# A change to a kernel

A Trainium2 kernel in raw Bass. Each change is traced through the code before it is run; then its result is given, and at the end why.

## The inputs

From the reference program:

~~~python
kernel_name = 'mk_xattn_ffn_d1_seqx_r8_02c0a2'
~~~

The reference program's inputs, by name, type and shape:

~~~text
x: float32 [4, 256, 128]
ctx_512: float32 [4, 64, 64]
L0_xattn_Wk: float32 [128, 128]
L0_xattn_bk: float32 [128]
L0_xattn_Wq: float32 [128, 128]
L0_xattn_bq: float32 [128]
L0_xattn_Wv: float32 [128, 128]
L0_xattn_bv: float32 [128]
L0_xattn_Wck: float32 [64, 128]
L0_xattn_bck: float32 [128]
L0_xattn_Wcq: float32 [128, 128]
L0_xattn_bcq: float32 [128]
L0_xattn_Wcv: float32 [64, 128]
L0_xattn_bcv: float32 [128]
L0_xattn_Wp: float32 [128, 128]
L0_xattn_bp: float32 [128]
L0_ffn_Wr: float32 [128, 32]
L0_ffn_br: float32 [32]
L0_ffn_Wg_s: float32 [128, 64]
L0_ffn_bg_s: float32 [64]
L0_ffn_Wu_s: float32 [128, 64]
L0_ffn_bu_s: float32 [64]
L0_ffn_Wd_s: float32 [64, 128]
L0_ffn_bd_s: float32 [128]
L0_ffn_Wg: float32 [32, 128, 64]
L0_ffn_bg: float32 [32, 64]
L0_ffn_Wu: float32 [32, 128, 64]
L0_ffn_bu: float32 [32, 64]
L0_ffn_Wd: float32 [32, 64, 128]
L0_ffn_bd: float32 [32, 128]
~~~

## The kernel

This version passes the check below. Parts that the changes do not touch are left out, as marked.

~~~python
from contextlib import ExitStack
import concourse.bass as bass
from concourse import mybir
F32 = mybir.dt.float32
F32R = mybir.dt.float32r
BF16 = mybir.dt.bfloat16
ACT = mybir.ActivationFunctionType
ALU = mybir.AluOpType
AX = mybir.AxisListType
P = 128
BATCH, SEQ, C = 4, 256, 128
CTX, CTX_C = 64, 64
HEADS, D = 16, 8
GROUP = 4
GROUPS = HEADS // GROUP
STEPS = BATCH * GROUPS
TOKENS = BATCH * SEQ
CTX_KEYS = BATCH * CTX
TILES = TOKENS // P
CHUNK = 512
CHUNKS = TOKENS // CHUNK
PARTS = 3
QUERY_PARTS, KEY_PARTS = (0, 1, 0), (0, 0, 1)
NORM_GROUPS = ((0, 2), (2, 4), (4, 8))
SHIFT_ROW = PARTS * GROUP * D
ROWS = SHIFT_ROW + GROUP
PART = GROUP * D
RING = 4
EXPERTS, TOP, INNER = 32, 8, 64
SPREADS = 4
SPREAD_UNITS = 4
PAIRS = EXPERTS // 2
UNITS = PAIRS + 1
# ... lines 34 to 37 left out
BIAS_GATE, BIAS_UP = 0, UNITS
BIAS_Q, BIAS_K, BIAS_CQ, BIAS_CK = range(2 * UNITS, 2 * UNITS + 4)
BIAS_ROWS = 2 * UNITS + 4
ORDER = ((1, BIAS_K), (0, BIAS_Q), (2, BIAS_CQ))
LEAD = 6
LAST = 4
WORK = ([(u, c) for c in range(CHUNKS) for u in range(LEAD)]
# ... lines 45 to 48 left out
SLOTS = 6
ROUND_STEP = STEPS - SLOTS
LAST_USE = {u: max(n for n, e in enumerate(WORK) if e[0] == u) for u in range(UNITS)}
FIRST_USE = {u: min(n for n, e in enumerate(WORK) if e[0] == u) for u in range(UNITS)}
SPLIT_AT = {LAST_USE[u - SLOTS] + 4: u for u in range(SLOTS, UNITS)}
CHUNK_DONE = [max(n for n, e in enumerate(WORK) if e[1] == c) for c in range(CHUNKS)]
# ... lines 55 to 61 stand in the diff
            return (until or stack).enter_context(nc.sbuf_tensor(name, shape, dt))
        def sem(name):
            return stack.enter_context(nc.semaphore(name))
        psum = stack.enter_context(nc.psum_tensor("psum", [P, 8, CHUNK], F32))
        ident = sb("ident", [P, P])
# ... lines 67 to 74 left out
        w_qkv = sb("w_qkv", [P, 5, C])
        w_qkv_hi = sb("w_qkv_hi", [P, 5, C], F32R)
        w_qkv_lo = sb("w_qkv_lo", [P, 5, C], F32R)
        w_ctx = sb("w_ctx", [CTX_C, 2, C])
# ... lines 79 to 81 left out
        bias_rows = sb("bias_rows", [2 * UNITS, P])
        qkc_bias = sb("qkc_bias", [4, C])
        bias_cols = sb("bias_cols", [P, BIAS_ROWS])
        b_wide = sb("b_wide", [P, 3, C])
        b_r = sb("b_r", [P, EXPERTS])
        b_down = sb("b_down", [P, C])
# ... lines 88 to 97 left out
        xT_hi = sb("xT_hi", [P, TOKENS], F32R)
        xT_lo = sb("xT_lo", [P, TOKENS], F32R)
        ctxT = sb("ctxT", [CTX_C, BATCH, 2, CTX])
        value = sb("value", [P, TILES, HEADS, D + 1])
        cvalue = sb("cvalue", [P, BATCH, HEADS // 2, 32 + D + 1])
# ... lines 103 to 118 left out
        route = sb("route", [P, 2, 2, P])
        routeT = sb("routeT", [P, TOKENS], F32R)
        with ExitStack() as attention:
            queries = sb("queries", [P, 2, BATCH, 2, SEQ], F32R, until=attention)
            keys = sb("keys", [P, 2, TOKENS], F32R, until=attention)
# ... lines 124 to 138 left out
        in_small = sem("in_small")
# ... lines 140 to 143 left out
        in_w_cv = sem("in_w_cv")
        in_w_kq = sem("in_w_kq")
        in_w_cqv = sem("in_w_cqv")
        in_w_p = sem("in_w_p")
        in_wide = sem("in_wide")
        in_bp = sem("in_bp")
        in_router = sem("in_router")
        in_down_bias = sem("in_down_bias")
        in_ffn = [sem(f"in_ffn{k}") for k in range(SLOTS)]
        placed_k = [[sem(f"placed_k{k}_{g}") for g in range(GROUPS)] for k in range(2)]
        placed_q = [[sem(f"placed_q{k}_{g}") for g in range(GROUPS)] for k in range(2)]
        placed_ck = [sem(f"placed_ck{g}") for g in range(GROUPS)]
# ... lines 156 to 161 stand in the diff
        have_causal = sem("have_causal")
# ... lines 163 to 166 left out
        selected = sem("selected")
# ... lines 168 to 175 left out
        have_bias_cols = sem("have_bias_cols")
        have_ffn_bias = sem("have_ffn_bias")
# ... lines 178 to 180 left out
        qkc_split = sem("qkc_split")
        have_value = sem("have_value")
        have_cvalue = sem("have_cvalue")
# ... lines 184 to 187 left out
        out_zeroed = sem("out_zeroed")
        max_done = sem("max_done")
        normalized = sem("normalized")
        yT_split = sem("yT_split")
        x1_ready = sem("x1_ready")
        var2_ready = sem("var2_ready")
        x2_normed = sem("x2_normed")
        x2T_split = sem("x2T_split")
        w_r_split = sem("w_r_split")
        b_down_split = sem("b_down_split")
        logits_ready = sem("logits_ready")
# ... lines 199 to 209 left out
        qkc_rounded = sem("qkc_rounded")
# ... lines 211 to 225 left out
        t_bias = sem("t_bias")
        t_ffn_bias = sem("t_ffn_bias")
        t_ctx = sem("t_ctx")
        m_ck = sem("m_ck")
        m_cv = sem("m_cv")
        t_x = sem("t_x")
        m_qkc = sem("m_qkc")
# ... lines 233 to 250 left out
        def row(v):
            return v.rearrange("(o n) -> o n", o=1)
        def bank(n, cols=CHUNK):
            return psum[:, n, 0:cols]
        def tokens(b, tile=None):
# ... lines 256 to 263 stand in the diff
                tail_at.setdefault(4 * b + 6 + n, []).append((name, b))
            between_at[4 * b + 8] = [("norm", b)]
            late_at[4 * b + 11] = [("route_turn", b)]
# ... lines 267 to 288 left out
        def projected(b, n, half):
# ... lines 290 to 295 stand in the diff
            return hid_lo_done, VECTOR_LO.index(n) + 1
        def routed(n):
            return sum(u != SHARED for u, _ in WORK[:n])
        def rows_of(n):
            return slice(INNER if WORK[n][0] == SHARED else 0, P)
        HALF = CHUNK // 2
        HALVES = (slice(0, HALF), slice(HALF, CHUNK))
# ... lines 303 to 316 stand in the diff
            for part, half in enumerate(KEY_PARTS):
                eng.dma_start(ckey_rows[rows_of_part(part), g, :].bitcast(F32),
                              ckeys[PART * g:PART * (g + 1), half, :].bitcast(F32)).then_inc(placed_ck[g], 16)
        def key_block(i, j):
            b, g = divmod(i, GROUPS)
            return (key_blocks[0:ROWS, i % RING, j, :], key_rows[0:ROWS, b % 2, g, :].bitcast(F32),
                    head_mask[0:ROWS, j:j + 1])
        def ckey_block(g, j):
            return (ckey_blocks[0:ROWS, g, :, j, :],
# ... lines 326 to 333 stand in the diff
                if b >= 2:
                    i = 4 * (b - 2) + g
                    sp.wait_ge(v_blocks_set, 2 * i + 2)
                    sp.wait_ge(a_blocks_set, 2 * i + 2)
                    sp.wait_ge(m_st, 4 * i + 4)
                place_keys(sp, b, g)
                if g == 0:
                    sp.wait_ge(qkc_rounded, 3 * b + 3)
                    sp.wait_ge(qkc_split, 3 * b + 3)
                place_queries(sp, b, g)
        def load_unit(sp, u):
            slot = u % SLOTS
            if u >= SLOTS:
                sp.wait_ge(ffn_lo, u - SLOTS + 1)
# ... lines 348 to 358 left out
        def _(sp):
# ... lines 360 to 363 left out
            sp.dma_start(w_qkv[:, 1, :], w["Wk"]).then_inc(in_w_kq, 16)
            load_x(1)
            sp.dma_start(w_qkv[:, 0, :], w["Wq"]).then_inc(in_w_kq, 16)
            for name, r0 in (("bk", BIAS_K), ("bck", BIAS_CK)):
                sp.dma_start(qkc_bias[r0 - BIAS_Q:r0 - BIAS_Q + 1, :], row(w[name])).then_inc(in_k_bias, 16)
            sp.dma_start(w_qkv[:, 2, :], w["Wcq"]).then_inc(in_w_cqv, 16)
            sp.dma_start(w_qkv[:, 3, :], w["Wv"]).then_inc(in_w_cqv, 16)
            load_x(2)
# ... lines 372 to 398 stand in the diff
                sp.dma_start(out_t[:, first:end, :], result[:, first:end, :]).then_inc(stored, 16)
            sp.wait_ge(stored, 16 * 3)
        @block.gpsimd
        def _(pool):
            chained = [0]
            def chain(ins):
                chained[0] += 1
                ins.then_inc(g_chain, 1)
                pool.wait_ge(g_chain, chained[0])
            chain(pool.memset(ident[:, :], 0.0))
            pool.affine_select(out=ident[:, :], in_=ident[:, :], compare_op=ALU.not_equal, fill=1.0, base=0,
# ... lines 410 to 415 stand in the diff
                pool.tensor_tensor(rstd[:, lo:hi], var_eps[:, lo:hi], minus_half[:, 0:hi - lo],
# ... lines 417 to 419 left out
            pool.affine_select(out=causal[:, :, :], in_=causal[:, :, :], compare_op=ALU.is_ge, fill=MASKED, base=0,
                               pattern=[[0, GROUP], [-1, P]], channel_multiplier=1).then_inc(have_causal, 1)
            pool.wait_ge(x_normed, NORM_GROUPS[0][1])
            pool.memset(value[:, :, :, D:D + 1], 1.0).then_inc(zeroed, 1)
            pool.memset(ckey_rows[:, :, :].bitcast(F32), -1.0).then_inc(ckey_rows_set, 1)
            chain(pool.memset(cvalue[:, :, :, :], 0.0))
            first_rstd(1)
            pool.wait_ge(ck_rounded, 1)
# ... lines 428 to 445 stand in the diff
                ins.then_inc(have_x_bp, 1)
# ... lines 447 to 459 left out
            def split_unit(u):
                k = u % SLOTS
                pool.wait_ge(ffn_rounded, u + 1)
                ins = pool.tensor_tensor(w_ffn_lo[:, k, :, :], w_ffn[:, k, :, :], w_ffn_hi[:, k, :, :].bitcast(F32),
# ... lines 464 to 478 left out
            for i in range(STEPS):
                pool.wait_ge(exp_done, 4 * i + 2)
                for_k0 = probs[:, i % 2, 0:2, :].rearrange("p c (j q) -> p (c j) q", j=2)[:, :, 0:P]
                pool.affine_select(out=for_k0, in_=for_k0, compare_op=ALU.is_ge, fill=0.0, base=0,
                                   pattern=[[0, GROUP], [1, P]], channel_multiplier=-1).then_inc(selected, 1)
                pool.wait_ge(exp_done, 4 * i + 3)
                for_k1 = probs[:, i % 2, 2, :].rearrange("p (j q) -> p j q", j=GROUP)
                pool.affine_select(out=for_k1, in_=for_k1, compare_op=ALU.is_ge, fill=0.0, base=0,
                                   pattern=[[0, GROUP], [1, P]], channel_multiplier=-1).then_inc(selected, 1)
                if i >= 2:
# ... lines 489 to 499 stand in the diff
                    split_unit(i - ROUND_STEP)
# ... lines 501 to 515 left out
        def _(act):
            act.dma_start(ctx_sb[:, :, :], ctx.rearrange("(h a) k c -> (a k) h c", a=2)).then_inc(in_ctx, 16)
            act.dma_start(w_ctx[:, 0, :], w["Wck"]).then_inc(in_w_ck, 16)
            for name, r0 in (("bq", BIAS_Q), ("bcq", BIAS_CQ)):
                act.dma_start(qkc_bias[r0 - BIAS_Q:r0 - BIAS_Q + 1, :], row(w[name])).then_inc(in_q_bias, 16)
            def expand(i):
                b, g = divmod(i, GROUPS)
                if i == 0:
                    act.wait_ge(have_mask, 1)
                act.wait_ge(placed_k[b % 2][g], 48 * (b // 2 + 1))
                if i >= RING:
                    act.wait_ge(m_st, 4 * (i - RING) + 4)
                for j in (2, 3):
                    blocks, rows, mine = key_block(i, j)
                    act.activation(blocks, rows, ACT.Identity, scale=mine).then_inc(a_blocks_set, 1)
            def expand_ctx(g):
                act.wait_ge(placed_ck[g], 48)
                for j in (2, 3):
                    blocks, rows, mine = ckey_block(g, j)
                    act.activation(blocks, rows, ACT.Identity, scale=mine).then_inc(a_ckey_blocks_set, 1)
            def copy_hi(dst, src, done):
                act.copy(dst, src).then_inc(done, 1)
# ... lines 538 to 541 left out
            for n in (1, 0):
                ins = act.copy(w_qkv_hi[:, n, :], w_qkv[:, n, :])
            ins.then_inc(w_qkv_rounded, 1)
# ... lines 545 to 552 stand in the diff
                    act.wait_ge(have_bias_cols, 1)
# ... lines 554 to 569 stand in the diff
                act.wait_ge(t_max, i + 1)
                act.copy(query_rows[SHIFT_ROW:ROWS, b % 2, g, :, :],
                         psum[0:GROUP, B_MISC, :].rearrange("p (s n) -> p s n", s=2)).then_inc(shift_placed, 1)
# ... lines 573 to 579 left out
            def copy_out(i):
# ... lines 581 to 583 left out
                act.copy(o_sb[:, i % 2, :], bank(B_OUT)).then_inc(o_copied, 1)
            def round_unit(u):
                k = u % SLOTS
                act.wait_ge(in_ffn[k], 48 * (u // SLOTS + 1))
                if u >= SLOTS:
# ... lines 589 to 594 stand in the diff
                if name == "x2_turn":
                    act.wait_ge(t_x2, b + 1)
                    copy_hi(xT_hi[:, tokens(b)], bank(B_MISC, SEQ), x2T_rounded)
                if name == "route_turn":
                    act.wait_ge(t_route, b + 1)
                    act.copy(routeT[:, tokens(b)], bank(B_MISC, SEQ)).then_inc(routeT_ready, 1)
            def tail_rest(name, b):
                if name == "router":
                    act.wait_ge(logits_ready, b + 1)
                    act.activation(exp_neg[:, :, :], logits[:, :, :], ACT.Exp, scale=-1.0).then_inc(exp_neg_ready, 1)
            expand(1)
# ... lines 606 to 613 stand in the diff
                    shift(i + 1)
# ... lines 615 to 621 stand in the diff
                    copy_hi(w_r_hi[:, :], w_r[:, :], w_r_rounded)
                    act.wait_ge(in_down_bias, 48)
                    copy_hi(b_down_hi[:, :], b_down[:, :], b_down_rounded)
# ... lines 625 to 640 left out
            def left_over(n, slot):
# ... lines 642 to 645 left out
                name, b = v_beside.get((n, slot), ("", 0))
                if name == "router":
                    tail_rest(name, b)
            act.wait_ge(have_ffn_bias, 1)
            for k in range(2):
                for g in range(GROUPS):
                    act.wait_ge(placed_k[k][g], 96)
                    act.wait_ge(placed_q[k][g], 96)
            for g in range(GROUPS):
                act.wait_ge(placed_ck[g], 48)
            for n in range(ITEMS + 1):
                if n < ITEMS:
                    u, _ = WORK[n]
                    act.wait_ge(m_gate, n + 1)
# ... lines 660 to 665 left out
                    for part in (slice(0, CHUNK),) if n < LAST_ITEM else HALVES:
                        act.activation(gate[rows_of(n), n % 3, part], psum[of, B_GATE + n % 2, part], ACT.Silu,
                                       bias=bias_cols[of, BIAS_GATE + u:BIAS_GATE + u + 1]).then_inc(gate_done, 1)
# ... lines 669 to 693 left out
        def _(dve):
            chained = [0]
            def chain(ins):
                chained[0] += 1
                ins.then_inc(v_chain, 1)
                dve.wait_ge(v_chain, chained[0])
# ... lines 700 to 707 left out
            def lo_half(dst, src, hi, done):
                return dve.tensor_tensor(dst, src, hi.bitcast(F32), ALU.subtract).then_inc(done, 1)
# ... lines 710 to 712 left out
            def norm(k):
                dve.wait_ge(have_rstd, k + 1)
                for t in range(*NORM_GROUPS[k]):
                    dve.tensor_scalar(x1[:, t, :], x_sb[:, t, :], moments[:, t, 0:1], rstd[:, t:t + 1],
                                      ALU.subtract, ALU.mult).then_inc(x_normed, 1)
            def expand(i):
                b, g = divmod(i, GROUPS)
                dve.wait_ge(placed_k[b % 2][g], 48 * (b // 2 + 1))
                if i >= RING:
                    dve.wait_ge(m_st, 4 * (i - RING) + 4)
                for j in (0, 1):
                    blocks, rows, mine = key_block(i, j)
                    dve.tensor_scalar(blocks, rows, mine, None, ALU.mult).then_inc(v_blocks_set, 1)
            def expand_ctx(g):
                dve.wait_ge(placed_ck[g], 48)
                for j in (0, 1):
                    blocks, rows, mine = ckey_block(g, j)
                    dve.tensor_scalar(blocks, rows, mine, None, ALU.mult).then_inc(v_ckey_blocks_set, 1)
# ... lines 731 to 733 left out
            dve.memset(bank(B_OUT), 0.0).then_inc(out_zeroed, 1)
# ... lines 735 to 739 left out
            dve.tensor_tensor(head_mask[:, :], head_mask[:, :], ident[:, SHIFT_ROW:ROWS], ALU.add).then_inc(have_mask, 1)
# ... lines 741 to 747 left out
            def value_add(dst, src, which, done):
                dve.tensor_tensor(dst, src, which, ALU.add).then_inc(done, 1)
            def split_x(b):
                dve.wait_ge(xT_rounded, b + 1)
                lo_half(xT_lo[:, tokens(b)], bank(b % 2, SEQ), xT_hi[:, tokens(b)], xT_split)
# ... lines 753 to 759 stand in the diff
            def values(b):
                dve.wait_ge(m_v, b + 1)
                if b == 0:
                    dve.wait_ge(in_wide, 32)
                    dve.wait_ge(zeroed, 1)
                value_add(value[:, 2 * b:2 * b + 2, :, 0:D],
                          bank(B_VALUE, SEQ).rearrange("p (t h d) -> p t h d", t=2, h=HEADS),
                          b_wide[:, 0, :].rearrange("p (h d) -> p h d", h=HEADS).unsqueeze(1)
                          .to_broadcast([P, 2, HEADS, D]), have_value)
            split_x(0)
# ... lines 770 to 776 stand in the diff
            dve.wait_ge(ck_rounded, 1)
            dve.scalar_tensor_tensor(out=ckeys[:, 1, :], in0=bank(B_CK, CTX_KEYS),
# ... lines 779 to 806 stand in the diff
                    dve.wait_ge(t_max, i - 1)
                def tile_0():
                    dve.tensor_reduce(to[:, 0, :], bank(B_NAT0).rearrange("p (j k) -> p j k", j=GROUP),
                                      AX.X, ALU.max).then_inc(max_done, 1)
                def tile_1():
                    dve.tensor_reduce(to[:, 1, :],
                                      psum[:, B_NAT1:B_NAT1 + 2, :].rearrange("p k (j c) -> p j k c", j=GROUP),
                                      AX.XY, ALU.max).then_inc(max_done, 1)
                def context():
                    dve.tensor_reduce(to[:, 2:4, :],
                                      bank(B_NATC).rearrange("p (t j k) -> p t j k", t=2, j=GROUP),
                                      AX.X, ALU.max).then_inc(max_done, 1)
                dve.wait_ge(m_nat, 3 * i + 1)
                tile_0()
# ... lines 821 to 832 stand in the diff
                for name, b in between_at.get(i - 2, ()):
                    long_part(name, b)
                if outputs >= 0:
                    normalize(outputs)
                dve.wait_ge(m_nat, 3 * i + 3)
                tile_1()
            def normalize(i):
# ... lines 840 to 844 left out
                dve.tensor_tensor(o_norm[:, i % 2, :].rearrange("p (j d) -> p j d", d=D), turned[:, :, 0:D],
                                  r_den[:, :].unsqueeze(2).to_broadcast([P, 16, D]), ALU.mult)\
# ... lines 847 to 855 stand in the diff
                if name == "project":
                    dve.wait_ge(m_proj, b + 1)
                    dve.wait_ge(have_x_bp, b + 1)
                    dve.tensor_tensor(x1[:, mine, :], bank(B_MISC, SEQ).rearrange("p (t c) -> p t c", t=2),
                                      x_sb[:, mine, :], ALU.add).then_inc(x1_ready, 1)
# ... lines 861 to 869 left out
            def tail_rest(name, b):
                mine = slice(2 * b, 2 * b + 2)
# ... lines 872 to 883 left out
            def long_part(name, b):
                mine = slice(2 * b, 2 * b + 2)
                if name == "norm":
                    dve.wait_ge(have_rstd, len(NORM_GROUPS) + b + 1)
                    for t in range(2):
                        k = 2 * b + t
                        dve.tensor_scalar(x2_norm[:, t, :], x1[:, k, :], moments[:, k, 0:1], rstd[:, k:k + 1],
                                          ALU.subtract, ALU.mult).then_inc(x2_normed, 1)
                if name == "weights":
# ... lines 893 to 897 left out
                    chain(dve.tensor_tensor(affinity[:, :, :], affinity[:, :, :],
                                            r_top[:, :].unsqueeze(2).to_broadcast([P, 2, EXPERTS]), ALU.mult))
# ... lines 900 to 923 stand in the diff
                if i + 2 < STEPS:
                    maxima(i + 2, i - 2)
# ... lines 926 to 931 left out
                if ("router", (i - 10) // 4) in tail_at.get(i - 1, ()):
# ... lines 933 to 939 stand in the diff
                    lo_half(w_r_lo[:, :], w_r[:, :], w_r_hi[:, :], w_r_split)
# ... lines 941 to 960 left out
            def lower_half(n):
                dve.wait_ge(hid_rounded, n + 1)
                dve.wait_ge(m_down, n - 2)
                k, rows = n % 3, rows_of(n)
                lo_half(hid_lo[rows, k, :], hid[rows, k, :], hid_hi[rows, k, :], hid_lo_done)
            for n in range(ITEMS):
# ... lines 967 to 969 left out
                u, _ = WORK[n]
# ... lines 971 to 1014 left out
        def _(pe):
            misc_read = []
            def take_misc(reader, count):
                if misc_read:
                    pe.wait_ge(*misc_read.pop())
                if reader:
                    misc_read.append((reader, count))
            def product3(dst, w_hi, w_lo, x_hi, x_lo, start=True, stop=True):
                pe.matmul(dst, w_hi, x_hi, start=start, stop=False, skip_group_check=True)
                pe.matmul(dst, w_hi, x_lo, start=False, stop=False, skip_group_check=True)
                return pe.matmul(dst, w_lo, x_hi, start=False, stop=stop, skip_group_check=True)
# ... lines 1026 to 1031 left out
                ins.then_inc(t_x, 1)
            def project(b):
# ... lines 1034 to 1048 stand in the diff
                                   w_qkv_lo[:, 3, :])
                ins.then_inc(m_v, 1)
# ... lines 1051 to 1057 left out
            pe.wait_ge(in_w_ck, 16)
            pe.matmul(bank(B_CK, CTX_KEYS), w_ctx[:, 0, :], ctxT[:, :, 0, :], start=True,
# ... lines 1060 to 1078 stand in the diff
                if i:
# ... lines 1080 to 1086 stand in the diff
                pe.wait_ge(v_blocks_set, 2 * i + 2)
                pe.wait_ge(a_blocks_set, 2 * i + 2)
                pe.wait_ge(placed_q[b % 2][g], 48 * (b // 2 + 1))
                blocks = key_blocks[0:KR, i % RING, :, :]
# ... lines 1091 to 1098 left out
                    masked(bank(B_NAT1), 1, 0)
                    masked(bank(B_NAT1 + 1), 1, 1).then_inc(m_nat, 1)
# ... lines 1101 to 1110 stand in the diff
                                    ckey_blocks[0:KR, g, b, :, :], start=True, stop=True)
                ins.then_inc(m_nat, 1)
# ... lines 1113 to 1143 left out
            def attend_self(i):
                b, g = divmod(i, GROUPS)
# ... lines 1146 to 1152 stand in the diff
                              probs[:, i % 2, j // 2, SEQ * (j % 2):SEQ * (j % 2 + 1)], start=True, stop=False,
                              skip_group_check=True)
                pe.wait_ge(selected, 2 * i + 2)
# ... lines 1156 to 1166 left out
            def turn_out(i):
                pe.wait_ge(o_copied, i + 1)
                take_misc(normalized, i + 1)
                for n in range(4):
                    ins = pe.transpose(psum[:, B_MISC, P * n:P * (n + 1)], o_sb[:, i % 2, P * n:P * (n + 1)],
# ... lines 1172 to 1184 stand in the diff
                        ins = pe.transpose(psum[:, B_MISC, P * t:P * (t + 1)], y_nat[:, b % 2, t, :], ident[:, :])
                    ins.then_inc(t_y, 1)
                if name == "project":
                    pe.wait_ge(yT_split, b + 1)
                    pe.wait_ge(w_qkv_split, 3)
                    for t in range(2):
                        mine = slice(P * t, P * (t + 1))
# ... lines 1192 to 1199 left out
                if name == "router":
                    pe.wait_ge(x2T_split, b + 1)
# ... lines 1202 to 1206 left out
                if name == "route_turn":
                    pe.wait_ge(route_ready, b + 1)
# ... lines 1209 to 1220 stand in the diff
                if i + 1 < STEPS:
# ... lines 1222 to 1327 left out
~~~

## The check

Each version is built for the chip and then run in the instruction-level simulator with its race detector on. The run must end, and the outputs must be finite and agree with the reference within bounds. A version can fail by a data race, a semaphore race, a deadlock, NaN or inf, wrong values, a read of memory that it has not written, or a refusal by the build. The simulator fills memory that was never written with NaN and refuses most reads of bytes that still belong to an earlier tile.

## Change 1, to the kernel above

~~~diff
--- before.py
+++ after.py
@@ -55,7 +55,9 @@
 assert all(n < FIRST_USE[u] for n, u in SPLIT_AT.items()) and len(SPLIT_AT) == UNITS - SLOTS
 B_NAT0, B_NATC, B_NAT1, B_ST, B_OUT, B_MISC = 0, 1, 2, 4, 6, 7
 B_GATE, B_UP, B_WIDE = 0, 2, 4
-B_QKC, B_VALUE, B_CV, B_CK = 4, 7, 2, 3
+B_QKC, B_VALUE, B_BIAS, B_CK = 4, 7, 2, 3
+B_CV = B_OUT
+FIRST_BATCHES = 2
 def build(nc, x, ctx, w, out):
     with ExitStack() as stack:
         def sb(name, shape, dt=F32, until=None):
@@ -156,6 +158,9 @@
         stored = sem("stored")
         have_mask = sem("have_mask")
         rows_set = sem("rows_set")
+        bias_rows_set = sem("bias_rows_set")
+        b_down_set = sem("b_down_set")
+        pool_ckey_blocks_set = sem("pool_ckey_blocks_set")
         ckey_rows_set = sem("ckey_rows_set")
         zeroed = sem("zeroed")
         have_ident = sem("have_ident")
@@ -256,8 +261,10 @@
             lo = b * SEQ + (tile or 0) * P
             return slice(lo, lo + (SEQ if tile is None else P))
         TAIL = ("y_turn", "project", "x2_turn", "router")
-        tail_at = {2: [("ffn_bias", 0)]}
-        late_at = {}
+        LOOPED = {n: part for n, part in enumerate(
+            [("qkc", 3 * b + n) for b in range(FIRST_BATCHES, BATCH) for n in range(3)])}
+        tail_at = {n: [part] for n, part in LOOPED.items()}
+        late_at = {0: [("values", 2)], 1: [("values", 3)]}
         between_at = {}
         for b in range(BATCH - 1):
             for n, name in enumerate(TAIL):
@@ -290,6 +297,8 @@
             if n == 0:
                 return keys[:, half, tokens(b)]
             return queries[:, half, b, n - 1, :]
+        def product_bank(b, n):
+            return bank(B_QKC + n if b < FIRST_BATCHES else B_MISC, SEQ)
         def lo_done(n):
             if n in POOL_LO:
                 return pool_lo_done, POOL_LO.index(n) + 1
@@ -303,14 +312,16 @@
         block = stack.enter_context(nc.Block())
         def rows_of_part(part):
             return slice(part, SHIFT_ROW, PARTS)
-        def place_keys(eng, b, g):
+        def place_keys(eng, b, g, parts=range(PARTS)):
             mine = slice(PART * g, PART * (g + 1))
-            for part, half in enumerate(KEY_PARTS):
+            for part in parts:
+                half = KEY_PARTS[part]
                 eng.dma_start(key_rows[rows_of_part(part), b % 2, g, :].bitcast(F32),
                               keys[mine, half, tokens(b)].bitcast(F32)).then_inc(placed_k[b % 2][g], 16)
-        def place_queries(eng, b, g):
+        def place_queries(eng, b, g, parts=range(PARTS)):
             mine = slice(PART * g, PART * (g + 1))
-            for part, half in enumerate(QUERY_PARTS):
+            for part in parts:
+                half = QUERY_PARTS[part]
                 eng.dma_start(query_rows[rows_of_part(part), b % 2, g, :, :].bitcast(F32),
                               queries[mine, half, b, :, :].bitcast(F32)).then_inc(placed_q[b % 2][g], 16)
         def place_ctx_keys(eng, g):
@@ -326,8 +337,6 @@
                     ckey_rows[0:ROWS, g, :].rearrange("p (b k) -> p b k", b=BATCH).bitcast(F32),
                     head_mask[0:ROWS, j:j + 1])
         def place_batch(sp, b):
-            if b == 0:
-                sp.wait_ge(rows_set, 1)
             sp.wait_ge(qkc_rounded, 3 * b + 1)
             sp.wait_ge(qkc_split, 3 * b + 1)
             for g in range(GROUPS):
@@ -372,27 +381,35 @@
             sp.dma_start(w_ctx[:, 1, :], w["Wcv"]).then_inc(in_w_cv, 16)
             for n, name in enumerate(("bv", "bcv")):
                 sp.dma_start(b_wide[:, n, :], row(w[name]).to_broadcast([P, C])).then_inc(in_wide, 16)
-            place_batch(sp, 0)
-            place_batch(sp, 1)
-            sp.dma_start(b_wide[:, 2, :], row(w["bp"]).to_broadcast([P, C])).then_inc(in_bp, 16)
-            sp.dma_start(w_qkv[:, 4, :], w["Wp"]).then_inc(in_w_p, 16)
-            sp.wait_ge(zeroed, 4)
+            sp.wait_ge(bias_rows_set, 1)
             for name, r0 in (("bg", BIAS_GATE), ("bu", BIAS_UP)):
                 sp.dma_start(bias_rows[r0:r0 + PAIRS, :],
                               w[name].rearrange("(p e) i -> p (e i)", e=2)).then_inc(in_small, 16)
             sp.dma_start(bias_rows[PAIRS:PAIRS + 1, 0:INNER], row(w["bg_s"])).then_inc(in_small, 16)
             sp.dma_start(bias_rows[BIAS_UP + PAIRS:BIAS_UP + UNITS, INNER:P], row(w["bu_s"])).then_inc(in_small, 16)
+            sp.wait_ge(rows_set, 1)
+            sp.wait_ge(qkc_rounded, 1)
+            place_keys(sp, 0, 0, (0, 1))
+            sp.wait_ge(qkc_split, 1)
+            place_keys(sp, 0, 0, (2,))
+            sp.wait_ge(qkc_split, 3)
+            place_queries(sp, 0, 0, (1,))
+            for g in range(1, GROUPS):
+                place_queries(sp, 0, g)
+            place_batch(sp, 1)
+            sp.dma_start(w_qkv[:, 4, :], w["Wp"]).then_inc(in_w_p, 16)
             sp.dma_start(w_r[:, :], w["Wr"]).then_inc(in_router, 16)
-            sp.dma_start(b_r[:, :], row(w["br"]).to_broadcast([P, EXPERTS])).then_inc(in_router, 16)
-            sp.wait_ge(zeroed, 5)
+            sp.wait_ge(b_down_set, 1)
             sp.dma_start(b_down[0:EXPERTS, :], w["bd"]).then_inc(in_down_bias, 16)
             sp.dma_start(b_down[EXPERTS:2 * EXPERTS, :], w["bd"]).then_inc(in_down_bias, 16)
             sp.dma_start(b_down[2 * EXPERTS:2 * EXPERTS + 1, :], row(w["bd_s"])).then_inc(in_down_bias, 16)
-            for u in range(SLOTS):
+            sp.dma_start(b_wide[:, 2, :], row(w["bp"]).to_broadcast([P, C])).then_inc(in_bp, 16)
+            sp.dma_start(b_r[:, :], row(w["br"]).to_broadcast([P, EXPERTS])).then_inc(in_router, 16)
+            place_batch(sp, 2)
+            for u in range(SLOTS // 2):
                 load_unit(sp, u)
-            place_batch(sp, 2)
             place_batch(sp, 3)
-            for u in range(SLOTS, UNITS):
+            for u in range(SLOTS // 2, UNITS):
                 load_unit(sp, u)
             for n, (first, end) in enumerate(((0, 4), (4, 6), (6, 8))):
                 sp.wait_ge(result_ready, n + 1)
@@ -410,6 +427,8 @@
                                pattern=[[-1, P]], channel_multiplier=1).then_inc(have_ident, 1)
             chain(pool.memset(minus_half[:, :], -0.5))
             pool.memset(key_rows[:, :, :, :].bitcast(F32), -1.0).then_inc(rows_set, 1)
+            pool.memset(bias_rows[:, :], 0.0).then_inc(bias_rows_set, 1)
+            pool.memset(b_down[:, :], 0.0).then_inc(b_down_set, 1)
             def first_rstd(k):
                 lo, hi = NORM_GROUPS[k]
                 pool.wait_ge(var_ready, k + 1)
@@ -428,18 +447,27 @@
             pool.wait_ge(ck_split, 1)
             pool.wait_ge(ckey_rows_set, 1)
             place_ctx_keys(pool, 0)
+            pool.wait_ge(qkc_rounded, 1)
+            pool.wait_ge(qkc_split, 1)
+            place_keys(pool, 0, 1)
             first_rstd(2)
-            for g in range(1, GROUPS):
-                place_ctx_keys(pool, g)
+            place_ctx_keys(pool, 1)
+            place_keys(pool, 0, 2)
             pool.wait_ge(have_rstd, 3)
             pool.memset(cvalue[0:CTX, :, :, D:D + 1], 1.0).then_inc(zeroed, 1)
             pool.wait_ge(zeroed, 2)
             pool.memset(cvalue[CTX:P, :, :, 32 + D:32 + D + 1], 1.0).then_inc(zeroed, 1)
-            pool.wait_ge(zeroed, 3)
-            pool.memset(bias_rows[:, :], 0.0).then_inc(zeroed, 1)
-            pool.memset(b_down[:, :], 0.0).then_inc(zeroed, 1)
-            chain(pool.memset(route[:, :, :, :], 0.0))
-            pool.memset(route[:, :, :, 2 * EXPERTS:2 * EXPERTS + 1], 1.0).then_inc(zeroed, 1)
+            place_ctx_keys(pool, 2)
+            place_keys(pool, 0, 3)
+            place_ctx_keys(pool, 3)
+            def expand_ctx(g):
+                pool.wait_ge(placed_ck[g], 48)
+                for j in range(GROUP):
+                    blocks, rows, mine = ckey_block(g, j)
+                    pool.tensor_tensor(blocks, rows, mine.unsqueeze(2).to_broadcast([ROWS, BATCH, CTX]),
+                                       ALU.mult).then_inc(pool_ckey_blocks_set, 1)
+            pool.wait_ge(have_mask, 1)
+            expand_ctx(2)
             def add_bp(b):
                 for t in (2 * b, 2 * b + 1):
                     ins = pool.tensor_tensor(x_sb[:, t, :], x_sb[:, t, :], b_wide[:, 2, :], ALU.add)
@@ -489,11 +517,18 @@
                     add_y(i - 2)
                 for name, b in tail_at.get(i, ()):
                     tail(name, b)
-                if i < BATCH:
-                    if i == 0:
+                if i == 0:
+                    expand_ctx(3)
+                    pool.wait_ge(zeroed, 3)
+                    chain(pool.memset(route[:, :, :, :], 0.0))
+                    pool.memset(route[:, :, :, 2 * EXPERTS:2 * EXPERTS + 1], 1.0).then_inc(zeroed, 1)
+                if i in (3, 5, 7, 9):
+                    if i == 3:
                         pool.wait_ge(in_bp, 16)
                         pool.wait_ge(x_normed, TILES)
-                    add_bp(i)
+                    add_bp(i // 2 - 1)
+                if i < BATCH:
+                    pass
                 elif i % 2 and i // 2 - 2 < SPREADS:
                     make_spread(i // 2 - 2)
                 if ROUND_STEP <= i < ROUND_STEP + SLOTS:
@@ -545,8 +580,13 @@
             def round_x(b):
                 act.wait_ge(t_x, b + 1)
                 copy_hi(xT_hi[:, tokens(b)], bank(b % 2, SEQ), xT_rounded)
+            def round_qkc(b, n):
+                bias = ORDER[n][1]
+                act.wait_ge(m_qkc, 3 * b + n + 1)
+                act.activation(projected(b, n, 0), product_bank(b, n), ACT.Identity,
+                               bias=bias_cols[:, bias:bias + 1]).then_inc(qkc_rounded, 1)
             round_x(0)
-            for b in range(BATCH):
+            for b in range(FIRST_BATCHES):
                 if b == 0:
                     act.wait_ge(in_w_cqv, 32)
                     act.copy(w_qkv_hi[:, 2:4, :], w_qkv[:, 2:4, :]).then_inc(w_qkv_rounded, 1)
@@ -554,16 +594,19 @@
                     act.wait_ge(m_ck, 1)
                     act.activation(ckeys[:, 0, :], bank(B_CK, CTX_KEYS), ACT.Identity,
                                    bias=bias_cols[:, BIAS_CK:BIAS_CK + 1]).then_inc(ck_rounded, 1)
-                for n, (tensor, bias) in enumerate(ORDER):
-                    act.wait_ge(m_qkc, 3 * b + n + 1)
-                    act.activation(projected(b, n, 0), bank(B_QKC + n, SEQ), ACT.Identity,
-                                   bias=bias_cols[:, bias:bias + 1]).then_inc(qkc_rounded, 1)
+                for n in range(3):
+                    round_qkc(b, n)
+                    if b == 0 and n == 2:
+                        act.wait_ge(rows_set, 1)
+                        act.wait_ge(qkc_rounded, 3)
+                        place_queries(act, 0, 0, (0, 2))
+                    if b == 1 and n == 0:
+                        expand(0)
                 if b == 0:
                     round_x(1)
                 if b == 1:
                     round_x(2)
                     round_x(3)
-                    expand(0)
                     expand_ctx(0)
             def shift(i):
                 b, g = divmod(i, GROUPS)
@@ -589,6 +632,8 @@
                     act.wait_ge(m_down, LAST_USE[u - SLOTS] + 1)
                 act.copy(w_ffn_hi[:, k, :, :], w_ffn[:, k, :, :]).then_inc(ffn_rounded, 1)
             def tail(name, b):
+                if name == "qkc":
+                    round_qkc(b // 3, b % 3)
                 if name == "y_turn":
                     act.wait_ge(t_y, b + 1)
                     copy_hi(yT_hi[:, :], bank(B_MISC, SEQ), yT_rounded)
@@ -606,8 +651,6 @@
             expand_ctx(1)
             shift(0)
             expand(2)
-            expand_ctx(2)
-            expand_ctx(3)
             for i in range(STEPS):
                 exps(i, (0,))
                 if i + 1 < STEPS:
@@ -615,7 +658,7 @@
                 exps(i, (1,))
                 if i + 3 < STEPS:
                     expand(i + 3)
-                if i == 2:
+                if i == 6:
                     act.wait_ge(in_w_p, 16)
                     act.copy(w_qkv_hi[:, 4, :], w_qkv[:, 4, :]).then_inc(w_qkv_rounded, 1)
                     act.wait_ge(in_router, 32)
@@ -753,7 +796,7 @@
             def split_qkc(b, n):
                 bias = ORDER[n][1]
                 dve.wait_ge(qkc_rounded, 3 * b + n + 1)
-                dve.scalar_tensor_tensor(out=projected(b, n, 1), in0=bank(B_QKC + n, SEQ),
+                dve.scalar_tensor_tensor(out=projected(b, n, 1), in0=product_bank(b, n),
                                          scalar=bias_cols[:, bias:bias + 1],
                                          in1=projected(b, n, 0).bitcast(F32),
                                          op0=ALU.add, op1=ALU.subtract).then_inc(qkc_split, 1)
@@ -770,7 +813,7 @@
             stats_of(1)
             dve.wait_ge(t_bias, 1)
             dve.tensor_copy(bias_cols[:, BIAS_Q:BIAS_ROWS],
-                            bank(B_CV, 4)).then_inc(have_bias_cols, 1)
+                            bank(B_BIAS, 4)).then_inc(have_bias_cols, 1)
             dve.wait_ge(w_qkv_rounded, 2)
             lo_weights(2)
             lo_half(w_qkv_lo[:, 3, :], w_qkv[:, 3, :], w_qkv_hi[:, 3, :], w_qkv_split)
@@ -779,28 +822,24 @@
                                      scalar=bias_cols[:, BIAS_CK:BIAS_CK + 1], in1=ckeys[:, 0, :].bitcast(F32),
                                      op0=ALU.add, op1=ALU.subtract).then_inc(ck_split, 1)
             split_qkc(0, 0)
+            norm(1)
             split_qkc(0, 1)
             split_qkc(0, 2)
-            norm(1)
             stats_of(2)
             split_x(1)
             values(0)
             dve.tensor_copy(ident_bf[:, :], ident[:, :])
             dve.tensor_copy(ident_r[:, :], ident[:, :]).then_inc(have_idents, 1)
             norm(2)
-            for n in range(3):
-                split_qkc(1, n)
-            split_x(2)
-            split_x(3)
-            values(1)
-            dve.wait_ge(m_cv, 1)
-            dve.wait_ge(zeroed, 3)
-            for h in range(2):
-                rows = slice(CTX * h, CTX * (h + 1))
-                src = psum[rows, B_CV, :].rearrange("p (b q e d) -> p b q e d", b=BATCH, e=2, d=D)[:, :, :, h, :]
-                wide = b_wide[rows, 1, :].rearrange("p (q e d) -> p q e d", e=2, d=D)[:, :, h, :]
-                value_add(cvalue[rows, :, :, 32 * h:32 * h + D], src,
-                          wide.unsqueeze(1).to_broadcast([CTX, BATCH, HEADS // 2, D]), have_cvalue)
+            def cvalues():
+                dve.wait_ge(m_cv, 1)
+                dve.wait_ge(zeroed, 3)
+                for h in range(2):
+                    rows = slice(CTX * h, CTX * (h + 1))
+                    src = psum[rows, B_CV, :].rearrange("p (b q e d) -> p b q e d", b=BATCH, e=2, d=D)[:, :, :, h, :]
+                    wide = b_wide[rows, 1, :].rearrange("p (q e d) -> p q e d", e=2, d=D)[:, :, h, :]
+                    value_add(cvalue[rows, :, :, 32 * h:32 * h + D], src,
+                              wide.unsqueeze(1).to_broadcast([CTX, BATCH, HEADS // 2, D]), have_cvalue)
             def maxima(i, outputs=-1):
                 to = row_max[:, i % 2, :, :]
                 if i >= 2:
@@ -821,12 +860,8 @@
                 if i == 0:
                     dve.wait_ge(m_nat, 2)
                     tile_1()
-                    split_qkc(BATCH - 1, 0)
-                    values(BATCH - 1)
                     dve.wait_ge(m_nat, 3)
                     context()
-                    split_qkc(BATCH - 1, 1)
-                    split_qkc(BATCH - 1, 2)
                     return
                 dve.wait_ge(m_nat, 3 * i + 2)
                 context()
@@ -847,9 +882,8 @@
                    .then_inc(normalized, 1)
             def tail(name, b):
                 mine = slice(2 * b, 2 * b + 2)
-                if name == "ffn_bias":
-                    dve.wait_ge(t_ffn_bias, 1)
-                    dve.tensor_copy(bias_cols[:, 0:2 * UNITS], bank(B_MISC, 2 * UNITS)).then_inc(have_ffn_bias, 1)
+                if name == "qkc":
+                    split_qkc(b // 3, b % 3)
                 if name == "y_turn":
                     dve.wait_ge(yT_rounded, b + 1)
                     lo_half(yT_lo[:, :], bank(B_MISC, SEQ), yT_hi[:, :], yT_split)
@@ -900,24 +934,29 @@
                     if b >= 2:
                         dve.wait_ge(t_route, b - 1)
                     if b == 0:
-                        dve.wait_ge(zeroed, 6)
+                        dve.wait_ge(zeroed, 4)
                     to = route[:, b % 2, :, :]
                     chain(dve.tensor_copy(to[:, :, 0:EXPERTS].bitcast(F32R), affinity[:, :, :]))
                     dve.tensor_tensor(to[:, :, EXPERTS:2 * EXPERTS], affinity[:, :, :], to[:, :, 0:EXPERTS],
                                       ALU.subtract).then_inc(route_ready, 1)
+            split_qkc(1, 0)
             dve.wait_ge(have_mask, 1)
             expand(0)
+            split_qkc(1, 1)
+            split_qkc(1, 2)
+            split_x(2)
+            split_x(3)
+            dve.wait_ge(t_ffn_bias, 1)
+            dve.tensor_copy(bias_cols[:, 0:2 * UNITS],
+                            psum[:, B_BIAS, GROUP:GROUP + 2 * UNITS]).then_inc(have_ffn_bias, 1)
             expand_ctx(0)
-            for n in range(3):
-                split_qkc(2, n)
-            values(2)
+            values(1)
+            maxima(0)
             expand(1)
             expand_ctx(1)
-            maxima(0)
+            maxima(1)
             expand(2)
-            expand_ctx(2)
-            expand_ctx(3)
-            maxima(1)
+            cvalues()
             for i in range(STEPS):
                 if i + 3 < STEPS:
                     expand(i + 3)
@@ -933,7 +972,10 @@
                     long_part("weights", (i - 10) // 4)
                 for name, b in tail_at.get(i, ()):
                     tail_rest(name, b)
-                if i == 2:
+                for name, b in late_at.get(i, ()):
+                    if name == "values":
+                        values(b)
+                if i == 6:
                     dve.wait_ge(w_qkv_rounded, 3)
                     lo_half(w_qkv_lo[:, 4, :], w_qkv[:, 4, :], w_qkv_hi[:, 4, :], w_qkv_split)
                     dve.wait_ge(w_r_rounded, 1)
@@ -1034,15 +1076,20 @@
                 pe.wait_ge(xT_split, b + 1)
                 if b == 0:
                     pe.wait_ge(w_qkv_split, 1)
-                for n, (tensor, _) in enumerate(ORDER):
+                for n in range(3):
                     if b:
                         pe.wait_ge(qkc_split, 3 * (b - 1) + n + 1)
                     if b == 0 and n == 2:
                         pe.wait_ge(w_qkv_split, 2)
-                    product3(bank(B_QKC + n, SEQ), w_qkv_hi[:, tensor, :], w_qkv_lo[:, tensor, :],
-                             xT_hi[:, tokens(b)], xT_lo[:, tokens(b)]).then_inc(m_qkc, 1)
+                    project_qkc(b, n)
                 if b:
                     pe.wait_ge(have_value, b)
+                project_values(b)
+            def project_qkc(b, n):
+                tensor = ORDER[n][0]
+                product3(product_bank(b, n), w_qkv_hi[:, tensor, :], w_qkv_lo[:, tensor, :],
+                         xT_hi[:, tokens(b)], xT_lo[:, tokens(b)]).then_inc(m_qkc, 1)
+            def project_values(b):
                 for k in range(2):
                     t = tokens(b, k)
                     ins = product3(psum[:, B_VALUE, P * k:P * (k + 1)], xT_hi[:, t], xT_lo[:, t], w_qkv_hi[:, 3, :],
@@ -1060,19 +1107,23 @@
                       stop=True).then_inc(m_ck, 1)
             pe.wait_ge(in_q_bias, 32)
             pe.wait_ge(in_k_bias, 32)
-            pe.transpose(bank(B_CV, 4), qkc_bias[:, :], ident[0:4, 0:4]).then_inc(t_bias, 1)
+            pe.transpose(bank(B_BIAS, 4), qkc_bias[:, :], ident[0:4, 0:4]).then_inc(t_bias, 1)
             pe.wait_ge(out_zeroed, 1)
             project(0)
             turn_x(1)
-            pe.wait_ge(in_w_cv, 16)
-            pe.wait_ge(have_bias_cols, 1)
-            for b in range(BATCH):
-                ins = pe.matmul(psum[:, B_CV, C * b:C * (b + 1)], ctxT[:, b, :, :], w_ctx[:, 1, :], start=True,
-                                stop=True)
-            ins.then_inc(m_cv, 1)
+            pe.wait_ge(in_small, 64)
+            pe.transpose(psum[:, B_BIAS, GROUP:GROUP + 2 * UNITS], bias_rows[:, :],
+                         ident[0:2 * UNITS, 0:2 * UNITS]).then_inc(t_ffn_bias, 1)
             project(1)
             turn_x(2)
             turn_x(3)
+            def context_values():
+                pe.wait_ge(in_w_cv, 16)
+                pe.wait_ge(qkc_split, 3 * FIRST_BATCHES)
+                for b in range(BATCH):
+                    ins = pe.matmul(psum[:, B_CV, C * b:C * (b + 1)], ctxT[:, b, :, :], w_ctx[:, 1, :], start=True,
+                                    stop=True)
+                ins.then_inc(m_cv, 1)
             def natural(i):
                 b, g = divmod(i, GROUPS)
                 KR = SHIFT_ROW
@@ -1080,7 +1131,7 @@
                     pe.wait_ge(max_done, 3 * i)
                 else:
                     pe.wait_ge(xT_split, BATCH)
-                    pe.wait_ge(have_cvalue, 2)
+                    pe.wait_ge(have_ffn_bias, 1)
                     pe.wait_ge(ck_split, 1)
                     pe.wait_ge(have_causal, 1)
                     pe.wait_ge(have_idents, 1)
@@ -1101,10 +1152,11 @@
                 masked(bank(B_NAT0), 0, 0).then_inc(m_nat, 1)
                 if i == 0:
                     tile_1()
-                    project(BATCH - 1)
-                if b == 0:
+                if b == 0 and g < 2:
                     pe.wait_ge(v_ckey_blocks_set, 2 * g + 2)
                     pe.wait_ge(a_ckey_blocks_set, 2 * g + 2)
+                if b == 0 and g >= 2:
+                    pe.wait_ge(pool_ckey_blocks_set, GROUP * (g - 1))
                 for t in range(2):
                     ins = pe.matmul(psum[:, B_NATC, SEQ * t:SEQ * (t + 1)],
                                     query_rows[0:KR, b % 2, g, 1, P * t:P * (t + 1)],
@@ -1146,7 +1198,8 @@
                 if i:
                     pe.wait_ge(o_copied, i)
                 else:
-                    pe.wait_ge(out_zeroed, 1)
+                    pe.wait_ge(have_cvalue, 2)
+                pe.wait_ge(have_value, b + 1)
                 pe.wait_ge(selected, 2 * i + 1)
                 for j in range(GROUP):
                     pe.matmul(psum[32 * j:32 * j + D + 1, B_OUT, 0:SEQ], value[:, 2 * b, GROUP * g + j, :],
@@ -1172,13 +1225,13 @@
                                        ident[:, :])
                 ins.then_inc(t_out, 1)
             def tail(name, b):
-                take_misc({"ffn_bias": have_ffn_bias, "y_turn": yT_split, "project": x1_ready, "x2_turn": x2T_split,
-                           "router": logits_ready,
+                take_misc({"qkc": qkc_split, "values": have_value, "y_turn": yT_split, "project": x1_ready,
+                           "x2_turn": x2T_split, "router": logits_ready,
                            "route_turn": routeT_ready}[name], b + 1)
-                if name == "ffn_bias":
-                    pe.wait_ge(in_small, 64)
-                    pe.transpose(bank(B_MISC, 2 * UNITS), bias_rows[:, :],
-                                 ident[0:2 * UNITS, 0:2 * UNITS]).then_inc(t_ffn_bias, 1)
+                if name == "qkc":
+                    project_qkc(b // 3, b % 3)
+                if name == "values":
+                    project_values(b)
                 if name == "y_turn":
                     pe.wait_ge(y_added, 4 * b + 4)
                     for t in range(2):
@@ -1209,12 +1262,11 @@
                     for t in range(2):
                         ins = pe.transpose(psum[:, B_MISC, P * t:P * (t + 1)], route[:, b % 2, t, :], ident[:, :])
                     ins.then_inc(t_route, 1)
-            project(2)
             natural(0)
-            pe.wait_ge(have_value, BATCH)
+            context_values()
+            pe.wait_ge(have_value, FIRST_BATCHES)
             turn_max(0)
             natural(1)
-            pe.wait_ge(qkc_split, 3 * BATCH)
             for i in range(STEPS):
                 scores(i, 0)
                 scores(i, 1)
~~~

### Trace

1. Hunks in order.
- Constants: bank 2 becomes `B_BIAS`; `B_CV = B_OUT` (6); `FIRST_BATCHES = 2`.
- New semaphores `bias_rows_set`, `b_down_set`, `pool_ckey_blocks_set`.
- `tail_at[0..5]` = ("qkc", 6..11); `late_at` 0, 1 = ("values", 2), ("values", 3).
- `product_bank`: banks 4..6 for b<2, `B_MISC` (7) otherwise.
- `place_keys`/`place_queries` take `parts`; `place_batch` loses the `rows_set` wait.
- SP: loads reordered; batch 0 placement shared with ACT and Pool.
- Pool: memsets moved, `place_keys(pool, 0, 1..3)`, new `expand_ctx` (g=2, 3), `add_bp` at i=3,5,7,9.
- ACT: `round_qkc`, `place_queries(act, 0, 0, (0, 2))`, `expand(0)` earlier, Wp rounding at i=6.
- DVE: `cvalues()`, ffn-bias copy from bank 2, `values(b)` in the loop, `zeroed` 6 to 4.
- PE: `project` split up, ffn-bias transpose into bank 2, `context_values()`, new waits, `qkc_split >= 12` removed.

2. `zeroed` counts: value ones 1, cvalue 2 and 3, route ones 4. DVE's waits for 3 and 4 match. `pool.wait_ge(zeroed, 3)` precedes the fourth increment, so the count is unambiguous. `bias_rows` and `b_down` loads wait on their own semaphores.

3. Placement of batch 0. `placed_k[0][0]`: SP parts 0,1,2 give 48. `placed_k[0][1..3]`: Pool, 48 each. `placed_q[0][0]`: ACT two parts plus SP one gives 48. Batch 2 brings each to 96, matching the final waits. Parts (0,1) of `KEY_PARTS` are half 0, covered by `qkc_rounded >= 1`; part 2 is half 1, after `qkc_split >= 1`. Query parts 0,2 are half 0, after `act.wait_ge(qkc_rounded, 3)`; part 1 follows `qkc_split >= 3`, which itself follows the rounding.
Does Pool's DMA into `key_rows` race its own memset? No Pool wait on `rows_set` is printed, but `chain(pool.memset(cvalue...))` waits for a later Pool instruction. The Trainium skill ("GPSIMD Engine Reference") has an instruction complete when all eight cores finish, each core working in FIFO order, so the earlier memset is done.
`placed_k[0][1..3]` is now incremented from the Pool queue for batch 0 and the SP queue for batch 2. The SP increments wait for `v_blocks_set >= 2i+2`, which follows the wait for 48. Whether one semaphore may serve both queue kinds, the Trainium skill does not say.

4. Bank 2. PE writes columns 0:4 (`t_bias`), DVE reads them (`have_bias_cols`), then PE writes columns 4:38 (`UNITS` = 17, so 34 columns). The wait `pe.wait_ge(have_bias_cols, 1)` went with the removed block. Can the second transpose overlap the DVE read? The Trainium skill ("PSUM — Partial Sum Buffer") counts disjoint columns of one bank and quadrant as a collision. The DVE copy stands before the `lo_half` of `w_qkv_lo[:, 3]`, and after `lo_weights(2)` no new order arises for it, since the copy precedes both. `project(0)` waits `w_qkv_split >= 2` at n=2. `lo_weights` increments are left out. If `lo_weights(2)` does not increment, count 2 is the `w_qkv_lo[:, 3]` op; either way an increment reaching 2 from `lo_weights(2)` or later comes after the copy, and the "project" tail's count of 3 for weight 4 implies 2 is the weight-3 op. The transpose follows `project(0)` on PE, so the order holds through DVE's FIFO queue. `natural(0)` overwrites bank 2 after `have_ffn_bias >= 1`.

5. Bank 6. `context_values()` waits `qkc_split >= 6`, the last read of `B_QKC + 2` for b=1. DVE `cvalues()` reads after `m_cv`; `attend_self(0)` waits `have_cvalue >= 2` before writing. The bank now holds context values instead of earlier query projections when attention starts. The passing code also overwrote the zeroing memset with projections in bank 6, so the rows attention leaves unwritten hold finite data in both versions: the four context matmuls cover all 128 partitions and 512 columns, and the printed attention matmuls use `start=True`.

6. Bank 7 before the loop. `project(1)` writes values; DVE `values(1)` reads; PE waits `have_value >= 2` before `turn_max(0)`. That closes it.

7. Bank 7 in the loop. Each tail calls `take_misc`: "qkc" b=6 registers (`qkc_split`, 7), up to 12; "values" registers `have_value` 3 and 4. `split_qkc` waits for `qkc_rounded`, so the ACT read and DVE read are serial and the later one is registered. `project_values` writes `B_VALUE` = 7 = `B_MISC`, consistent. Increments stay in order: `m_qkc` 7..12 at i=0..5, `m_v` 3 and 4 at i=0, 1. Key collisions in `tail_at`: existing entries start at 4b+6 = 6; `late_at` at 11. None overlap. xT for batches 2, 3 is covered by `xT_split >= BATCH` in `natural(0)`.

8. Deadlock, prologue. PE `natural(0)` needs `have_ffn_bias`, `v_blocks_set >= 2`, `v_ckey_blocks_set >= 2`; DVE issues all three before `maxima(0)`. DVE `split_qkc(1,0)` needs ACT `round_qkc(1,0)`, which precedes ACT `expand(0)`; `have_mask` comes early. `in_small` loads precede the SP placement waits. `turn_max(0)` needs `values(1)`, issued before `maxima(0)`. `natural(1)` needs DVE `expand(1)`, `expand_ctx(1)`, which follow `maxima(0)`, fed by `natural(0)`. `cvalues()` follows `maxima(1)`, and PE needs it only at `attend_self(0)`. DVE `expand(2)` needs Pool's DMAs, which follow `first_rstd(2)` and its wait for `var_ready`, raised by DVE's earlier `stats_of(2)`. No cycle forms.

9. Deadlock, loop. Batch 2 keys are split at i=0, its last queries at i=2. SP `place_batch(2)` group g waits `m_st >= 4g+4` (step g). Consumers: `expand(i+3)` with index 8 at i=5, `natural(8)` near i=6. Batch 3: keys at i=3, queries at i=5; at g=0 SP waits `qkc_split >= 12` after placing keys; `expand(12)` comes at i=9. SP batch 1 placement needs `qkc_split >= 6`, before the loop. Pool `expand_ctx(3)` at i=0 follows `selected` for step 0; PE needs `pool_ckey_blocks_set >= 8` at `natural(3)`, and `>= 4` at `natural(2)`, given before the loop. In the DVE loop, "values" runs after the tails; the next PE user of bank 7 waits on it. The PE loop order (lines 1222 on) and part of the DVE loop are left out, so the relative position of `late_at` there is not traceable; DVE's earlier `maxima(i+2)` in step i depends on PE work the passing code issued for such steps.

10. Moved setup. `add_bp(0..3)` at i=3,5,7,9; "project" for b=0 at i=7, b=1 at 11, b=2 at 15: in time. Wp rounding at i=6 precedes the PE "project" at i=7 waiting `w_qkv_split >= 3`; `w_qkv_rounded >= 3` matches. Router first at i=9. Units 0..2 load after `place_batch(2)` (step 3), units 3..5 after step 7; `ROUND_STEP` = 10.

11. Pool `tensor_tensor` in `expand_ctx`: SBUF operands only, shape [100, 4, 64]; `mine` [100,1] unsqueezed to [100,1,1] and broadcast. `head_mask` is covered by `have_mask`, `ckey_rows` by `placed_ck[g] >= 48`. The dtype of `ckey_blocks` is left out; Pool's `split_unit` shows a comparable write into a split-weight buffer, and no printed rule forbids this one.

12. No certain fault emerges. Possible ones, ranked: a race at bank 2, where the second transpose relies on the indirect order through `w_qkv_split >= 2` in `project(0)`; Pool's placement against its own memset, closed by the `chain` on the cvalue memset; a cycle in the unprinted loop order. The riskiest new access is the bank 2 transpose, closed by `pe.wait_ge(w_qkv_split, 2)`. The forecast is a pass, with moderate confidence.

Verdict before the run: it passes the check (chance of passing: 57 in 100).

### Result

The version failed with a data race.

~~~text
RaceCondition: Serialization hazard (Pool instruction with Q7 core 0 writing SBUF partitions 64-79 then Pool instruction with Q7 core 4 writing SBUF partitions 64-79): the earlier instruction is Pool instruction #33 and engine Pool is only synchronized with Pool instructions through #32 when the current instruction issues; two Q7 cores both reading, or both writing, the same 16 SBUF partitions at the same time can corrupt data and hang the Pool engine (seen on trn2 hardware). Make the Pool engine wait for the earlier instruction's completion before it issues the current one.
Earlier instruction:
I-319 :  PL Memset wait:S[zeroed]>=2 out=[dt.float32@cvalue_set+84008:[[1312, 64], [41, 32]]] mode=Const constant=1065353216  update:S[zeroed]++1
Current instruction:
I-331 :  PL TensorTensor wait:S[placed_ck2]>=48 out=[dt.float32r@ckey_blocks_set+2048:[[4096, 100], [256, 4], [1, 64]]] in=[dt.float32@ckey_rows_set+512:[[1024, 100], [1, 256]], dt.float32@head_mask_set:[[4, 100], [0, 4], [0, 64]]] op=AluOpType.mult  update:S[pool_ckey_blocks_set]++1
~~~

## Trying a fix

The message pairs Pool instruction #33, the memset of `cvalue[CTX:P, :, :, 32 + D:32 + D + 1]`, with the first multiply of `expand_ctx(2)`. The memset starts at partition 64, so Q7 core 0 serves partitions 64-79; the multiply starts at partition 0, so core 4 serves them. The memset waits for `zeroed` 2 and raises it to 3. Change 1 moved `pool.wait_ge(zeroed, 3)` into the loop at `i == 0` and put `expand_ctx(2)` before it. The waits in between, for `have_mask` and `placed_ck[2]`, count nothing that follows the memset's completion, so Pool is synchronized only through #32. The repair can supply a wait for the memset's own increment before the first later Pool compute instruction. Directly before `expand_ctx(2)` it leaves the placement DMAs unheld. The moved wait can stay.

~~~diff
--- before.py
+++ after.py
@@ -467,4 +467,5 @@
                     pool.tensor_tensor(blocks, rows, mine.unsqueeze(2).to_broadcast([ROWS, BATCH, CTX]),
                                        ALU.mult).then_inc(pool_ckey_blocks_set, 1)
+            pool.wait_ge(zeroed, 3)
             pool.wait_ge(have_mask, 1)
             expand_ctx(2)
~~~

Pool now issues the multiply only after `zeroed` reaches 3, which the memset's completion brings. The printed Pool instructions after it start at partition 0, so their cores keep the same partitions. The wait cannot deadlock: all three increments come from earlier Pool instructions, and the fourth stays behind it. What remains is a fault that this one hid, likely in the reordered bank 2 or bank 7 work or in the unprinted PE loop, so a pass is likely but not sure. Chance of passing: 71 in 100.

The patched version stopped with an error in the simulator.

~~~text
RuntimeError: Attempt to update semaphore #123 placed_k0_1 but it's being used by a software dma
~~~

### A second try, on top of the first

The Q7 hazard is gone; the run now shows another fault that it hid. The message refuses an update of `placed_k0_1` because a software DMA already uses it. `place_keys(pool, 0, 1)`, with its two siblings, is such a DMA: Pool raises `placed_k[0][1..3]` for batch 0, and `place_batch(sp, 2)` raises the same semaphores from SP. SP's update comes after `v_blocks_set`, so after the wait for 48; being apart in time does not help. The repair here keeps one kind of queue per semaphore. Separate semaphores would alter the counts, and left-out lines likely wait for 96. Issuing these keys from SP keeps all counts and the split with ACT. Pool's two `qkc` waits go too. `placed_ck` stays with Pool alone; `placed_q[0][0]` has only SP and ACT.

~~~diff
--- before.py
+++ after.py
@@ -393,4 +393,6 @@
             sp.wait_ge(qkc_split, 1)
             place_keys(sp, 0, 0, (2,))
+            for g in range(1, GROUPS):
+                place_keys(sp, 0, g)
             sp.wait_ge(qkc_split, 3)
             place_queries(sp, 0, 0, (1,))
@@ -448,10 +450,6 @@
             pool.wait_ge(ckey_rows_set, 1)
             place_ctx_keys(pool, 0)
-            pool.wait_ge(qkc_rounded, 1)
-            pool.wait_ge(qkc_split, 1)
-            place_keys(pool, 0, 1)
             first_rstd(2)
             place_ctx_keys(pool, 1)
-            place_keys(pool, 0, 2)
             pool.wait_ge(have_rstd, 3)
             pool.memset(cvalue[0:CTX, :, :, D:D + 1], 1.0).then_inc(zeroed, 1)
@@ -459,5 +457,4 @@
             pool.memset(cvalue[CTX:P, :, :, 32 + D:32 + D + 1], 1.0).then_inc(zeroed, 1)
             place_ctx_keys(pool, 2)
-            place_keys(pool, 0, 3)
             place_ctx_keys(pool, 3)
             def expand_ctx(g):
~~~

Each `placed_k[0][g]` is raised only by SP, 48 for batch 0 and 96 after batch 2, as the waits expect. SP has waited for `rows_set`, `qkc_rounded` 1 and `qkc_split` 1 before these DMAs, and none of these depends on them, so no cycle forms. The risk left is a later fault that the stop hid: SP and ACT both raise `placed_q[0][0]`, and the bank 7 order rests on unprinted loop lines. A pass is somewhat more likely than not. Chance of passing: 70 in 100.

The patched version passed the check.

The run confirms both repairs together in the simulator; the patched version was not run on a chip. The wait cures the Q7 overlap, and one queue kind per semaphore cures the refusal. Given up is Pool's share of batch 0 placement: nine key DMAs now come from SP. Separate Pool semaphores, with changed waits in both `expand` functions and before ACT's last loop, are another place to mend; the second try's remark on left-out waits was a guess.

## Why change 1 failed

Two rules decide the case. The first stands in its message; the second is read from its message together with the code. Two Q7 cores must not both read, or both write, the same 16 partitions at once, even in different tensors. In the kernel before the change, `pool.wait_ge(zeroed, 3)` stood directly after the memset and guarded it.

A semaphore that is being used by a software DMA may not be updated from another kind of queue; here it still counted as used after that DMA had finished. The Trainium skill ("DMA: Bandwidth & Descriptors") makes Pool's DMAs software-generated and those of SP and ACT hardware-generated. Before the change all batches were placed by `place_batch` from SP, so `placed_k` had one kind.

The run was simulated, so it does not itself show harm on a chip. The second message is a refusal and names no harm there. The first message says that such a pair of Pool instructions can corrupt data and hang the Pool engine, and that this was seen on trn2 hardware. The Trainium skill ("GPSIMD Engine Reference") agrees that consecutive Pool instructions are no barrier between cores.

The trace in hindsight. Step 2 touched the deciding line but treated it only as a count: "`pool.wait_ge(zeroed, 3)` precedes the fourth increment, so the count is unambiguous." It never asked what that wait ordered in its old position.

Step 3 saw that `placed_k[0][1..3]` was raised from the Pool queue and the SP queue, and asked whether one semaphore may serve both. It left the question open, and step 12 dropped it from the suspects. The second run answered it with a refusal.

Step 11 checked operands, shapes and producers for the Pool `expand_ctx`, but not the preceding Pool compute instruction. It did not ask whether two Pool instructions on different tensors need a wait between them.

The passing code showed the sign. The memset on `cvalue[CTX:P, ...]` had `pool.wait_ge(zeroed, 2)` before it and `pool.wait_ge(zeroed, 3)` after it. The diff deletes the second wait from that spot.

Step 12's "No certain fault emerges" is false. None of its three named suspects (the bank 2 transpose, the Pool key placement against the `key_rows` memset, a cycle in the unprinted loop order) is what either message reports. "The riskiest new access is the bank 2 transpose" is false too: the access that failed first was the new Pool `tensor_tensor`, and the patched version passes with that transpose untouched.

To carry over. When a change moves a Pool self-wait or adds a Pool compute instruction, find the earlier Pool compute instructions that may still be running and compare the start partitions of their operands, reads with reads and writes with writes. If different cores would serve the same 16 partitions, check for a completion wait between the two, even when the tensors are different. When a change moves a DMA to or from Pool, check that every other DMA on its semaphore is of the same kind.
